# A change to a kernel

A Trainium2 kernel in Tile for eight cores. Each change is traced through the code before it is run; then its result is given, and at the end why.

## The inputs

From the reference program:

~~~python
kernel_name = 'mk_adj_preln_d1_adj_r2_a31870'
_drawn_inputs = setup_float32
def setup_float32(seed: int=0):
    np.random.seed(seed)
    _w = jnp.asarray
    def _rec_inputs():
        import jax
        import jax.numpy as jnp
        _gk = jax.random.key(0)
        x = -0.001547 + 1.001 * jax.random.normal(jax.random.fold_in(_gk, 1), (1354, 64), jnp.float32)
        _w = (1.0 + jnp.arange(1354, dtype=jnp.float32)) ** (-0.5)
        _w = _w / _w.mean()
        _pij = jnp.clip(0.0118168 * _w[:, None] * _w[None, :], 0.0, 1.0)
        _a = jax.random.uniform(jax.random.fold_in(_gk, 2), (1354, 1354)) < _pij
        _a = jnp.logical_or(_a, jnp.eye(1354, dtype=bool))
        _af = _a.astype(jnp.float32)
        _af = _af * jax.random.uniform(jax.random.fold_in(_gk, 3), (1354, 1354), jnp.float32, 0.05, 1)
        adj = _af
        return (x, adj)
    x, adj = _rec_inputs()
    def _L0_gnn_setup():
        import jax, jax.numpy as jnp
        import numpy as np
        def _laplacian(A):
            d = jnp.sum(A, axis=-1)
            dinv = 1.0 / jnp.sqrt(d)
            return A * dinv[:, None] * dinv[None, :]
        def _poly(A, theta):
            t = jax.nn.sigmoid(theta)
            N = A.shape[-1]
            P = jnp.eye(N, dtype=A.dtype)
            seg = P
            for i in range(theta.shape[0]):
                seg = seg @ A
                P = P + seg * t[i]
            return P
        key = jax.random.key(0)
        k1, k2, k3, k4 = jax.random.split(key, 4)
        N, DIN, DOUT, K_CHEB = (2048, 64, 64, 2)
        return {'x': jax.random.normal(k1, (N, DIN), dtype=jnp.float32), 'A': jax.random.uniform(k2, (N, N), dtype=jnp.float32), 'theta': jax.random.normal(k3, (K_CHEB,), dtype=jnp.float32), 'W': jax.random.normal(k4, (DOUT, DIN), dtype=jnp.float32) / np.float32(np.sqrt(DIN)), 'b': jnp.zeros((DOUT,), dtype=jnp.float32), 'k': 4}
    _L0_gnn_all = _L0_gnn_setup()
    _L0_gnn_in = {k: v for k, v in _L0_gnn_all.items() if k in ('theta', 'W', 'b')}
    del _L0_gnn_all
    return {'x': x, 'adj': adj, 'L0_gnn_theta': _L0_gnn_in['theta'], 'L0_gnn_W': _L0_gnn_in['W'], 'L0_gnn_b': _L0_gnn_in['b']}
def setup_float32(seed=0):
    import zlib
    import numpy as np
    out = dict(_drawn_inputs(seed))
    spreads = {'L0_gnn_b': (0.0, 0.1)}
    factors = {'L0_gnn_theta': 64.0}
    for name, (base, spread) in spreads.items():
        noise = np.random.default_rng([zlib.crc32(name.encode()), seed]).standard_normal(out[name].shape)
        drawn = base * np.exp(spread * noise) if base else spread * noise
        out[name] = jnp.asarray(drawn.astype(out[name].dtype))
    for name, factor in factors.items():
        out[name] = (out[name] * factor).astype(out[name].dtype)
    return out
def setup_inputs():
    return {k: jnp.asarray(v).astype(jnp.bfloat16) for k, v in setup_float32(0).items()}
~~~

## The kernel

This version passes the check below.

~~~python
import numpy as np
import ml_dtypes
import concourse.bass as bass
from concourse import mybir
F32 = mybir.dt.float32
BF = mybir.dt.bfloat16
AL = mybir.AluOpType
AF = mybir.ActivationFunctionType
AX = mybir.AxisListType
N = 1354
NT = 11
B2 = 1018
KP = [128] * 8 + [112] * 3
BC = [512, 512, 330]
ZO = [0, 512, 768, 1024, 1226]
ZW = [512, 256, 256, 202, 128]
NEG = -(1.0 - 2.0 ** -22)
SWD = [256, 256, 224]
def input_shard_spec():
    return {}
def kernel(tc, ins, outs):
    nc = tc.nc
    x, A, theta, W, b = (ins[k] for k in ("x", "adj", "L0_gnn_theta", "L0_gnn_W", "L0_gnn_b"))
    out = outs[0]
    bf = ml_dtypes.bfloat16
    e2 = np.zeros((42, 98 + 336), np.float32)
    for i in range(42):
        e2[i, 98 + 112 * (i // 14) + i % 14] = 1.0
    e2_tab = nc.inline_tensor(e2.astype(bf), name="e2_tab")
    with tc.sbuf_pool(name="sb", bufs=1) as sb, tc.psum_pool(name="ps", bufs=1) as ps, tc.manual_schedule():
        def T(shape, dt, name):
            return sb.tile(shape, dt, name=name)
        def bank(name, tag, dt=F32):
            return ps.tile([128, 512 if dt == F32 else 1024], dt, name=name, tag=tag)
        Ac1 = T([128, N], BF, "Ac1")
        T2f = T([128, N], BF, "T2f")
        At = [T([128, NT, BC[i]], BF, f"At{i}") for i in range(3)]
        IB = T([128, 128], BF, "IB")
        E2 = T([106, 224], BF, "E2")
        SW = T([106, 106], F32, "SW")
        th = T([128, 2], BF, "th")
        t = T([128, 2], F32, "t")
        bb = T([128, 64], BF, "bb")
        Wn = T([64, 64], BF, "Wn")
        xo = T([128, 2, 64], BF, "xo")
        zl = T([128, 128], BF, "zl")
        on = T([128, 128], BF, "on")
        zr = T([128, 512], BF, "zr")
        KD = T([128, NT], F32, "KD")
        V2 = T([128, NT], BF, "V2")
        Q2 = T([128, 3, 2], BF, "Q2")
        QA = T([128, 8, 2], BF, "QA")
        qb2 = T([106, 736], F32, "qb2")
        g = T([128, NT, 64], BF, "g")
        YG1 = T([128, 8, 64], BF, "YG1")
        YG2 = T([112, 3, 64], BF, "YG2")
        own_d = T([128, 2], F32, "own_d")
        d1h = T([128, 3], F32, "d1h")
        eps = T([128, 1], F32, "eps")
        d2s = T([106, 1], F32, "d2s")
        dum = T([128, 1], F32, "dum")
        ee = T([128, 2], F32, "ee")
        nth = T([128, 2], F32, "nth")
        jnk = T([128, N], BF, "jnk")
        jnk2 = T([42, N], BF, "jnk2")
        qb = T([128, N], F32, "qb")
        Z1 = T([128, N + 32], F32, "Z1")
        Z2 = T([106, 736], F32, "Z2")
        def own1(src, c0, c1, i):
            return src[0:1024, c0:c1].rearrange("(p c) d -> p c d", c=8)[:, bass.ds(i, 1), :].rearrange(
                "p c d -> p (c d)")
        def own2(src, c0, c1, i):
            v = src[B2:N, c0:c1].rearrange("(t c p) d -> t c p d", t=3, c=8)
            return v[:, bass.ds(i, 1), :, :].rearrange("t c p d -> t (c p) d")
        def ktile(ap, s):
            if s < 8:
                return ap[:, 0:1024].rearrange("p (a c) -> p c a", c=8)[:, s, :]
            return ap[:, B2 + 112 * (s - 8):B2 + 112 * (s - 7)]
        hist = []
        def dma(depth, out_, in_, eng=None):
            i = (eng or nc.sync).dma_start(out=out_, in_=in_)
            if depth and len(hist) >= depth:
                tc.add_manual_dep(i.ins, hist[-depth].ins.name, mybir.DependencyInfo(
                    mybir.DependencyClass.Sync, mybir.DependencyReason.DATA), reason="pace loads")
            hist.append(i)
        def after(op):
            tc.add_manual_dep(hist[-1].ins, op.ins.name, mybir.DependencyInfo(
                mybir.DependencyClass.Sync, mybir.DependencyReason.DATA), reason="pace loads")
        def load(depth, s0, s1, i, eng=None):
            p = KP[s0]
            c0, c1 = 512 * i, 512 * i + BC[i]
            if s0 < 8:
                src = A[0:1024, c0:c1].rearrange("(a c) d -> a c d", c=8)[:, s0:s1, :]
            else:
                r = B2 + 112 * (s0 - 8)
                src = A[r:r + 112 * (s1 - s0), c0:c1].rearrange("(s a) d -> a s d", a=112)
            dma(depth, At[i][0:p, s0:s1, :], src, eng)
        nc.vector.memset(T2f[32:64, :], 0.0)
        nc.vector.memset(d2s[:], 0.0)
        nc.vector.memset(own_d[:], 1.0)
        nc.gpsimd.memset(zl[:], 0.0)
        nc.gpsimd.memset(zr[:], 0.0)
        nc.gpsimd.dma_start(out=th[:], in_=theta[:].unsqueeze(0).broadcast_to([128, 2]))
        nc.gpsimd.memset(IB[:], 0.0)
        nc.gpsimd.affine_select(out=IB[:], in_=IB[:], compare_op=AL.not_equal, fill=1.0, base=0,
                                pattern=[[-1, 128]], channel_multiplier=1)
        nc.gpsimd.memset(ee[:], float(np.e))
        nc.gpsimd.memset(KD[:, 8:NT], 1.0)
        nc.gpsimd.memset(eps[:], 1e-5)
        nc.gpsimd.memset(dum[:], 1.0)
        nc.vector.memset(Z2[:], 0.0)
        nc.vector.memset(qb2[:], 0.0)
        nc.vector.memset(SW[:], 0.0)
        nc.vector.memset(E2[:], 0.0)
        pidv = nc.vector.partition_id()
        for arm in tc.SwitchCoreId([mybir.EngineType.SP, mybir.EngineType.Pool], n=512):
            me = arm.logical % 8
            nc.gpsimd.dma_start(out=xo[:, 0, :], in_=own1(x, 0, 64, me))
            nc.gpsimd.dma_start(out=xo[0:42, 1, :], in_=own2(x, 0, 64, me))
            nc.sync.dma_start(out=Ac1[:, 0:1024], in_=own1(A, 0, 1024, me))
            nc.sync.dma_start(out=Ac1[:, 1024:N], in_=own1(A, 1024, N, me))
            nc.sync.dma_start(out=T2f[0:42, :], in_=own2(A, 0, N, me))
            for s in range(4):
                load(0, s, s + 1, 0)
            for o, c0, c1 in ((0, 4, 1024), (1020, 1132, N)):
                nc.sync.dma_start(out=T2f[64:106, o:o + c1 - c0], in_=own2(A, c0, c1, me))
            hist.clear()
        with tc.collective(replica_groups=[list(range(8))], sems=7,
                           shared_outs=[KD[:], V2[:], Q2[:], QA[:], g[:], YG1[:], YG2[:]]) as cc:
            sem = cc.sems
            def gather(i, o1, o2, K1, K2, K):
                i1 = cc.remote_dma_broadcast_einops(K1, o1, remote_sem=sem[i], repeat="R p f -> S p R f")
                i2 = cc.remote_dma_broadcast_einops(K2, o2, remote_sem=sem[i],
                                                    repeat="R (t p) f -> S (R p) t f", sizes={"p": 14})
                cc.wait_inc(sem[i], i1 + i2, acquire=[K[:]])
            nc.gpsimd.tensor_scalar(out=nth[:], in0=th[:], scalar1=-1.0, scalar2=88.0, op0=AL.mult, op1=AL.min)
            nc.gpsimd.tensor_tensor(out=nth[:], in0=ee[:], in1=nth[:], op=AL.pow)
            U1 = [bank(f"U1_{i}", f"u1_{i}") for i in range(2)] + [None, bank("U1_2", "u1_2")]
            U2 = [bank(f"U2_{i}", f"u2_{i}") for i in range(3)]
            for u, w in ((U1[0], 512), (U2[0], 256), (U1[1], 512), (U2[1], 256), (U2[2], 256), (U1[3], 512)):
                nc.tensor.matmul(u[:, 0:w], zl[:], zr[:, 0:w], start=True, stop=True, skip_group_check=True)
            def warm(n, w=512, i=3):
                for _ in range(n):
                    nc.tensor.matmul(U1[i][:, 0:w], zl[:], zr[:, 0:w], start=True, stop=True, skip_group_check=True)
            warm(1, 256)
            nc.scalar.activation(dum[:], dum[:], AF.Abs_reciprocal_sqrt)
            AT = T([128, NT, 170], BF, "AT")
            pA = bank("pA0", "A", BF)
            pB = bank("pB0", "B", BF)
            def rowsum(j, src, acc):
                return nc.vector.tensor_scalar(out=j, in0=src, scalar1=1.0, scalar2=0.0, op0=AL.mult, op1=AL.add,
                                        accum_out=acc)
            stt = T([128, 2, 6], F32, "stt")
            mv = T([128, 2, 2], F32, "mv")
            rs = T([128, 2], F32, "rs")
            hh = T([128, 2, 64], BF, "hh")
            hT = T([128, 256], BF, "hT")
            WT = T([128, 64], BF, "WT")
            go = T([128, 2, 64], BF, "go")
            xb = T([128, 2, 64], F32, "xb")
            PO = [128, 42]
            rdo = T([128, 2], F32, "rdo")
            sd = T([128, 2], F32, "sd")
            al = T([128, 2], F32, "al")
            ga = T([128, 2], F32, "ga")
            rowsum(jnk[:, 0:1024], Ac1[:, 0:1024], d1h[:, 0:1])
            r2 = nc.scalar.activation(jnk[:, 1024:N], Ac1[:, 1024:N], AF.Identity, accum_out=d1h[:, 1:2])
            rowsum(jnk2[:], T2f[0:42, :], own_d[0:42, 1:2])
            od = nc.vector.tensor_add(own_d[:, 0:1], d1h[:, 0:1], d1h[:, 1:2])
            load(0, 4, 5, 0)
            after(od)
            for s in range(5, NT):
                load(6, s, s + 1, 0)
            for s0, s1 in ((0, 1), (1, 2), (2, 3), (3, 4), (4, 5), (5, 6), (6, 7), (7, 8), (8, 10), (10, 11)):
                load(6, s0, s1, 1)
            for s0, s1 in ((0, 2), (2, 4), (4, 6), (6, 8), (8, 10), (10, 11)):
                load(5, s0, s1, 2)
            gather(0, own_d[:, 0:1], own_d[0:42, 1:2], KD[:, 0:8].unsqueeze(2), KD[0:112, 8:NT].unsqueeze(2), KD)
            for s in range(8):
                nc.tensor.transpose(pA[:, s * 128:(s + 1) * 128], ktile(Ac1[:], s), IB[:])
            for s in range(NT):
                nc.tensor.transpose(pB[0:KP[s], s * 42:(s + 1) * 42], ktile(T2f[0:42, :], s), IB[0:42, 0:42])
            pC = bank("pC0", "u1_2", BF)
            for s in range(8, NT):
                nc.tensor.transpose(pC[0:112, (s - 8) * 128:(s - 7) * 128], ktile(Ac1[:], s), IB[:])
            def feat(r):
                p = PO[r]
                nc.vector.bn_stats(out=stt[0:p, r, :], in_=xo[0:p, r, :])
                nc.vector.bn_aggr(out=mv[0:p, r, :], in_=stt[0:p, r, :])
                nc.vector.tensor_scalar(out=hh[0:p, r, :], in0=xo[0:p, r, :], scalar1=mv[0:p, r, 0:1], scalar2=0.0,
                                        op0=AL.subtract, op1=AL.max)
            def pre1(i):
                nc.scalar.activation(U1[i][:, 0:ZW[i]], Ac1[:, ZO[i]:ZO[i] + ZW[i]], AF.Identity, scale=t[:, 0:1])
            def pre2(i):
                if i < 2:
                    nc.scalar.activation(
                        U2[i][0:106, 0:256].rearrange("p (a c) -> p a c", c=4),
                        T2f[0:106, 512 * i:512 * i + 512].rearrange("p (a c) -> p a c", c=8)[:, :, 0:4],
                        AF.Identity, scale=t[0:106, 0:1])
                else:
                    nc.scalar.activation(U2[i][0:106, 0:224], T2f[0:106, B2:1242], AF.Identity, scale=t[0:106, 0:1])
            nc.scalar.copy(AT[:, 0:4, 42:170], pA[:, 0:512].rearrange("p (s c) -> p s c", c=128))
            nc.scalar.copy(AT[:, 4:8, 42:170], pA[:, 512:1024].rearrange("p (s c) -> p s c", c=128))
            nc.vector.tensor_scalar_add(nth[:], nth[:], 1.0)
            nc.vector.reciprocal(t[:], nth[:])
            nc.vector.tensor_copy(AT[:, 0:8, 0:42], pB[:, 0:336].rearrange("p (s c) -> p s c", c=42))
            rd = T([128, NT], F32, "rd")
            V1 = T([128, NT], BF, "V1")
            rdt = T([128, NT], F32, "rdt")
            nc.vector.tensor_copy(AT[0:112, 8:NT, 0:42], pB[0:112, 336:462].rearrange("p (s c) -> p s c", c=42))
            nc.scalar.copy(AT[0:112, 8:NT, 42:170], pC[0:112, 0:384].rearrange("p (s c) -> p s c", c=128))
            nc.scalar.activation(V1[:], KD[:], AF.Abs_reciprocal_sqrt)
            nc.vector.reciprocal(rd[:], KD[:])
            nc.vector.reciprocal(rdo[:], own_d[:])
            nc.gpsimd.memset(AT[0:6, 8, :], 0.0)
            nc.gpsimd.tensor_scalar_mul(rdt[:], rd[:], t[:, 1:2])
            def diag(i):
                lo, hi = ((0, 64), (64, 96), (96, 128))[i]
                v = U1[i][:, 0:ZW[i]].rearrange("p (a c) -> p a c", c=8)[lo:hi, :, bass.ds(pidv, 1)].rearrange(
                    "p a c -> p (a c)")
                nc.vector.scalar_tensor_tensor(out=v, in0=IB[lo:hi, lo:hi], scalar=own_d[lo:hi, 0:1], in1=v,
                                               op0=AL.mult, op1=AL.add)
            warm(2, i=1)
            def matvec(V, nm, tag):
                s_ = bank(nm, tag)
                for c, o in ((0, 42), (1, 0)):
                    for s in range(NT):
                        p = KP[s]
                        nc.tensor.matmul(s_[:, c:c + 1], AT[0:p, s, o:o + 128], V[0:p, s:s + 1],
                                         start=(s == 0), stop=(s == NT - 1))
                return s_
            L = T([128, NT, 170], BF, "L")
            def lscale(s, eng, two=False):
                p = KP[s]
                if two:
                    eng.tensor_scalar(out=L[0:p, s, :], in0=AT[0:p, s, :], scalar1=rd[0:p, s:s + 1],
                                      scalar2=t[0:p, 1:2], op0=AL.mult, op1=AL.mult)
                elif eng is nc.scalar:
                    nc.scalar.activation(L[0:p, s, :], AT[0:p, s, :], AF.Identity, scale=rdt[0:p, s:s + 1])
                else:
                    eng.tensor_scalar_mul(L[0:p, s, :], AT[0:p, s, :], rdt[0:p, s:s + 1])
            def main1(i, ks):
                for s in ks:
                    nc.tensor.matmul(U1[i][:, 0:ZW[i]], L[0:KP[s], s, 42:170],
                                     At[ZO[i] // 512][0:KP[s], s, ZO[i] % 512:ZO[i] % 512 + ZW[i]],
                                     start=False, stop=(s == NT - 1), skip_group_check=True)
            def main2(i, ks):
                for s in ks:
                    p = KP[s]
                    kw = dict(start=False, stop=(s == NT - 1), skip_group_check=True)
                    if i < 2:
                        v = At[i][0:p, s, :].rearrange("p (a c) -> p a c", c=8)
                        nc.tensor.matmul(U2[i][0:42, 0:256], L[0:p, s, 0:42], v[:, :, 0:4], **kw)
                        nc.tensor.matmul(U2[i][64:106, 0:256], L[0:p, s, 0:42], v[:, :, 4:8], **kw)
                    else:
                        nc.tensor.matmul(U2[i][0:42, 6:168], L[0:p, s, 0:42], At[2][0:p, s, 0:162], **kw)
                        nc.tensor.matmul(U2[i][64:106, 56:224], L[0:p, s, 0:42], At[2][0:p, s, 162:330], **kw)
            pre1(0)
            lscale(0, nc.vector, True)
            lscale(1, nc.vector, True)
            mv1 = matvec(V1, "mv1", "B")
            lscale(2, nc.vector)
            Vo = T([128, 2], BF, "Vo")
            be = T([128, 2], F32, "be")
            nc.vector.tensor_mul(Vo[:], mv1[:, 0:2], rdo[:])
            gather(1, Vo[:, 0:1], Vo[0:42, 1:2], V2[:, 0:8].unsqueeze(2), V2[0:112, 8:NT].unsqueeze(2), V2)
            for s, e in ((3, 1), (4, 0), (5, 0), (6, 1)):
                lscale(s, nc.scalar if e else nc.vector)
            main1(0, range(0, 7))
            nc.gpsimd.dma_start(out=Wn[:], in_=W[:, :])
            nc.gpsimd.dma_start(out=d2s[64:106, :], in_=own_d[0:42, 1:2])
            pidg = nc.gpsimd.partition_id()
            for o, a, c in ((0, 0, 0), (64, 168, 56)):
                nc.gpsimd.dma_start(out=E2[o:o + 42, c:c + 168], in_=e2_tab[:, bass.ds(98 + a - pidg * 14, 168)])
            nc.gpsimd.tensor_copy(SW[0:42, 64:106], IB[0:42, 0:42])
            nc.gpsimd.tensor_copy(SW[64:106, 0:42], IB[64:106, 64:106])
            nc.gpsimd.dma_start(out=bb[:], in_=b[:].unsqueeze(0).broadcast_to([128, 64]))
            for s, e in ((7, 0), (8, 0), (9, 1), (10, 0)):
                lscale(s, nc.scalar if e else nc.vector)
            nc.scalar.activation(sd[:], own_d[:], AF.Abs_reciprocal_sqrt)
            nc.vector.tensor_mul(sd[:], sd[:], own_d[:])
            nc.vector.tensor_scalar_mul(ga[:], sd[:], t[:, 0:1])
            nc.vector.tensor_scalar_mul(al[:], sd[:], t[:, 1:2])
            nc.vector.tensor_mul(be[:], mv1[:, 0:2], ga[:])
            nc.vector.tensor_add(be[:], be[:], own_d[:])
            pre1(1)
            pre2(0)
            diag(1)
            nc.vector.tensor_copy(d2s[0:42, :], own_d[0:42, 1:2])
            feat(0)
            nc.vector.memset(hT[:], 0.0)
            nc.vector.memset(WT[:], 0.0)
            mv2 = matvec(V2, "mv2", "A")
            qo = T([128, 2], F32, "qo")
            Qo = T([128, 2, 2], BF, "Qo")
            for r in range(2):
                nc.scalar.activation(qo[:, r:r + 1], mv2[:, r:r + 1], AF.Abs_reciprocal_sqrt, scale=al[:, r:r + 1],
                                     bias=be[:, r:r + 1])
                with nc.allow_low_precision("high part of a two-part value"):
                    nc.vector.tensor_copy(Qo[:, r, 0:1], qo[:, r:r + 1])
                nc.vector.tensor_sub(Qo[:, r, 1:2], qo[:, r:r + 1], Qo[:, r, 0:1])
            inc = cc.remote_dma_broadcast_einops(QA[:], Qo[:, 0, :], remote_sem=sem[2], repeat="R p f -> S p R f")
            cc.wait_inc(sem[2], inc, acquire=[QA[:]])
            inc = cc.remote_dma_broadcast_einops(Q2[0:112, :, :], Qo[0:42, 1, :], remote_sem=sem[6],
                                                 repeat="R (t p) f -> S (R p) t f", sizes={"p": 14})
            cc.wait_inc(sem[6], inc, acquire=[Q2[:]])
            pre2(1)
            main1(0, range(7, NT))
            pre2(2)
            feat(1)
            nc.vector.memset(on[:], 1.0)
            nc.vector.scalar_tensor_tensor(out=U2[2][0:106, 0:224], in0=E2[:], scalar=d2s[:], in1=U2[2][0:106, 0:224],
                                           op0=AL.mult, op1=AL.add)
            diag(0)
            def qcopy(i, pq):
                nc.scalar.copy(qb[:, 512 * i:512 * i + BC[i]], pq[:, 0:BC[i]])
                c0 = 256 * i
                if i < 2:
                    v = qb[:, 512 * i:512 * i + 512].rearrange("p (a c) -> p a c", c=8)
                    for lo, c in ((0, 0), (64, 4)):
                        nc.gpsimd.tensor_copy(qb2[lo:lo + 42, c0:c0 + 256].rearrange("p (a c) -> p a c", c=4),
                                              v[lo:lo + 42, :, c:c + 4])
                else:
                    nc.gpsimd.tensor_copy(qb2[0:42, c0 + 6:c0 + 168], qb[0:42, 1024:1186])
                    nc.gpsimd.tensor_copy(qb2[64:106, c0 + 56:c0 + 224], qb[64:106, 1186:N])
            def expand01():
                pq = [bank("pq0", "A"), bank("pq1", "B")]
                for s in range(8):
                    for h in range(2):
                        for i in range(2):
                            r = slice(64 * i, 64 * i + 64)
                            nc.tensor.matmul(pq[i][:].rearrange("p (a c) -> p c a", c=8)[:, s, :],
                                             QA[r, s, h:h + 1].broadcast_to([64, 128]), IB[r, r],
                                             start=(h == 0), stop=(h == 1))
                return pq
            def expand2(tag):
                pq = bank("pq2", tag)
                for s in range(8, NT):
                    a = 6 if s == 8 else 0
                    c = B2 + 112 * (s - 8) + a - 1024
                    for h in range(2):
                        nc.tensor.matmul(pq[:, c:c + 112 - a], Q2[0:112, s - 8, h:h + 1].broadcast_to([112, 128]),
                                         IB[0:112, a:112], start=(h == 0), stop=(h == 1))
                return pq
            c2 = T([106, 48], F32, "c2")
            m2 = c2[:, 0:24].rearrange("p (a b) -> p a b", b=8)
            f1 = T([128, 8], F32, "f1")
            f2 = T([106, 8], F32, "f2")
            def zmul1(i):
                c0, c1 = ZO[i], ZO[i] + ZW[i]
                nc.vector.tensor_mul(Z1[:, c0:c1], U1[i][:, 0:ZW[i]], qb[:, c0:c1])
            def zmax1(i):
                nc.vector.max(out=Z1[:, N + 8 * i:N + 8 * i + 8], in_=Z1[:, ZO[i]:ZO[i] + ZW[i]])
            def zmul2(i):
                c0, w = 256 * i, SWD[i]
                nc.vector.tensor_mul(Z2[:, c0:c0 + w], U2[i][0:106, 0:w], qb2[:, c0:c0 + w])
            def zmax2(i):
                nc.vector.max(out=m2[:, i, :], in_=Z2[:, 256 * i:256 * i + SWD[i]])
            M1 = T([128, N], BF, "M1")
            M2 = T([106, 736], BF, "M2")
            MT1 = T([128, NT, 128], BF, "MT1")
            MT2 = T([128, 6, 106], BF, "MT2")
            R2 = T([106, 736], BF, "R2")
            D2 = T([106, 106], BF, "D2")
            R1 = T([128, 336], BF, "R1")
            S1 = T([128, 336], BF, "S1")
            D1 = T([128, 128], BF, "D1")
            nf1 = T([128, 1], F32, "nf1")
            nf2 = T([106, 1], F32, "nf2")
            def mask(Mt, Zt, f, c0, c1):
                nc.vector.scalar_tensor_tensor(out=Mt[:, c0:c1], in0=Zt[:, c0:c1], scalar=f[:, 3:4],
                                               in1=Zt[:, c0:c1], op0=AL.is_ge, op1=AL.mult)
            main2(0, range(0, NT))
            pf = bank("pf", "u1_2", BF)
            nc.tensor.transpose(pf[0:64, 0:128], hh[:, 0, :], IB[:])
            nc.tensor.transpose(pf[0:64, 128:170], hh[0:42, 1, :], IB[0:42, 0:42])
            nc.tensor.transpose(pf[0:64, 192:256], Wn[:], IB[0:64, 0:64])
            nc.scalar.copy(hT[0:64, 0:170], pf[0:64, 0:170])
            nc.scalar.copy(WT[0:64, :], pf[0:64, 192:256])
            for r in range(2):
                nc.scalar.activation(rs[0:PO[r], r:r + 1], mv[0:PO[r], r, 1:2], AF.Abs_reciprocal_sqrt, bias=eps[0:PO[r], :])
            pq = expand01()
            qcopy(0, pq[0])
            qcopy(1, pq[1])
            zmul1(0)
            zmul2(0)
            zmax1(0)
            zmax2(0)
            main2(1, range(0, NT))
            pg = bank("pg", "u1_2")
            nc.tensor.matmul(pg[:, 0:64], hT[:, 0:128], WT[:], start=True, stop=True)
            nc.tensor.matmul(pg[:, 64:128], hT[:, 128:256], WT[:], start=True, stop=True)
            pq2 = expand2("A")
            nc.scalar.activation(go[:, 0, :], pg[:, 0:64], AF.Identity, scale=rs[:, 0:1])
            nc.scalar.activation(go[0:42, 1, :], pg[0:42, 64:128], AF.Identity, scale=rs[0:42, 1:2])
            qcopy(2, pq2)
            gather(3, go[:, 0, :], go[0:42, 1, :], g[:, 0:8, :], g[0:112, 8:NT, :], g)
            U1[2] = bank("U1_1b", "u2_0")
            pre1(2)
            diag(2)
            zmul2(1)
            zmax2(1)
            U1.append(bank("U1_3", "u2_1"))
            main1(1, range(NT))
            U1[3] = bank("U1_2b", "u1_2")
            warm(1, ZW[3])
            zmul1(1)
            pre1(3)
            pre1(4)
            nc.gpsimd.tensor_tensor(out=xb[:, 0, :], in0=xo[:, 0, :], in1=bb[:], op=AL.add)
            nc.gpsimd.tensor_tensor(out=xb[0:42, 1, :], in0=xo[0:42, 1, :], in1=bb[0:42], op=AL.add)
            nc.gpsimd.memset(g[0:6, 8, :], 0.0)
            main2(2, range(NT))
            zmul2(2)
            zmax2(2)
            zmax1(1)
            main1(2, range(0, 9))
            s_ = bank("sw", "B")
            nc.tensor.matmul(s_[0:106, 0:24], SW[:], c2[:, 0:24], start=True, stop=True)
            main1(2, range(9, NT))
            nc.vector.tensor_copy(c2[:, 24:48], s_[0:106, 0:24])
            nc.vector.max(out=f2[:], in_=c2[:])
            zmul1(2)
            nc.gpsimd.tensor_scalar_mul(nf2[:], f2[:, 3:4], NEG)
            nc.gpsimd.tensor_scalar(out=M2[:, 512:736], in0=Z2[:, 512:736], scalar1=f2[:, 3:4], scalar2=f2[:, 3:4],
                                    op0=AL.is_ge, op1=AL.mult)
            nc.gpsimd.tensor_scalar(out=D2[:], in0=IB[0:106, 0:106], scalar1=f2[:, 3:4], scalar2=0.5, op0=AL.mult,
                                    op1=AL.mult)
            nc.scalar.activation(R2[:], Z2[:], AF.Relu, bias=nf2[:])
            nc.scalar.activation(M2[:, 0:512], Z2[:, 0:512], AF.Sign, bias=nf2[:])
            zmax1(2)
            def rs_trans(pm, ks, D, n, ones, parts=(0, 1)):
                q = len(ks)
                o = pm[:, 0:q * 128].rearrange("p (s c) -> p s c", c=128)[:, :, 0:n]
                if ones and 0 in parts:
                    nc.tensor.matmul(o, on[0:n, :], D[:].unsqueeze(1).broadcast_to([n, q, n]), start=True, stop=False,
                                     skip_group_check=True)
                for h in parts:
                    for j, (a, b, p) in enumerate(ks):
                        nc.tensor.matmul(o[0:p, j, :], (a, b)[h], (IB, D)[h][0:n, 0:n],
                                         start=(not ones and h == 0 and j == 0), stop=(h == 1), skip_group_check=True)
            pms = []
            def mtrans2():
                for lo, hi, tag in ((4, 6, "u2_2"), (0, 2, "A"), (2, 4, "u1_0")):
                    pm = bank(f"pm2_{lo}", tag)
                    ks = []
                    for k in range(lo, hi):
                        if k < 4:
                            v = [X[:, 0:512].rearrange("p (a c) -> p c a", c=4)[:, k, :] for X in (R2, M2)]
                        else:
                            v = [X[:, 512 + 112 * (k - 4):624 + 112 * (k - 4)] for X in (R2, M2)]
                        ks.append((v[0], v[1], 128 if k < 4 else 112))
                    rs_trans(pm, ks, D2 if lo < 4 else IB, 106, lo < 4)
                    pms.append(pm)
            def mevac2(h):
                lo, hi, p = ((4, 6, 112), (0, 2, 128), (2, 4, 128))[h]
                nc.scalar.copy(MT2[0:p, lo:hi, :],
                               pms[h][0:p, 0:(hi - lo) * 128].rearrange("p (s c) -> p s c", c=128)[:, :, 0:106])
            main1(3, range(0, NT))
            main1(4, range(0, NT))
            zmul1(3)
            zmax1(3)
            mtrans2()
            mevac2(0)
            zmul1(4)
            nc.vector.max(out=f1[:], in_=Z1[:, ZO[4]:N + 32])
            def mask1(k0, k1):
                if k0 == 8:
                    nc.vector.scalar_tensor_tensor(out=M1[:, 1024:N], in0=Z1[:, 1024:N], scalar=f1[:, 3:4],
                                                   in1=Z1[:, 1024:N], op0=AL.is_ge, op1=AL.mult)
                    return
                z = Z1[:, 0:1024].rearrange("p (a c) -> p a c", c=8)[:, :, k0:k1]
                m = M1[:, 0:1024].rearrange("p (a c) -> p a c", c=8)[:, :, k0:k1]
                nc.vector.scalar_tensor_tensor(out=m, in0=z, scalar=f1[:, 3:4], in1=z, op0=AL.is_ge, op1=AL.mult)
            y1 = bank("y1", "B")
            y2 = bank("y2", "u1_1")
            prods = [(4, 0, 8), (4, 64, 9), (5, 0, 9), (5, 64, 10)]
            prods += [(k, o, k + (4 if o else 0)) for k in range(4) for o in (0, 64)]
            yo1 = T([128, 64], BF, "yo1")
            yo2 = T([42, 64], BF, "yo2")
            yt2 = T([42, 64], F32, "yt2")
            first1 = [True]
            def ymm1(ss, last=False):
                for s in ss:
                    nc.tensor.matmul(y1[:, 0:64], MT1[0:KP[s], s, :], g[0:KP[s], s, :], start=first1[0],
                                     stop=(last and s == ss[-1]))
                    first1[0] = False
            def trans1(tag, ss):
                pm = bank(f"pm1_{ss[0]}", tag, BF)
                for k, s in enumerate(ss):
                    nc.tensor.transpose(pm[0:KP[s], k * 128:(k + 1) * 128], ktile(M1[:], s), IB[:])
                return pm
            def evac1(pm, ss, eng):
                p = KP[ss[0]]
                d, v = MT1[0:p, ss[0]:ss[-1] + 1, :], pm[0:p, 0:len(ss) * 128].rearrange("p (s c) -> p s c", c=128)
                if eng is nc.scalar:
                    nc.scalar.copy(d, v)
                else:
                    nc.vector.tensor_copy(d, v)
            nc.gpsimd.tensor_scalar(out=S1[:], in0=Z1[:, B2:N], scalar1=f1[:, 3:4], scalar2=None, op0=AL.is_ge)
            mask1(0, 3)
            mask1(3, 6)
            mask1(6, 8)
            mevac2(1)
            nc.scalar.activation(nf1[:], f1[:, 3:4], AF.Identity, scale=-1.0)
            mevac2(2)
            nc.scalar.activation(R1[:], Z1[:, B2:N], AF.Relu, bias=nf1[:])
            nc.scalar.activation(D1[:], IB[:], AF.Identity, scale=f1[:, 3:4])
            for k, (c, o, s) in enumerate(prods):
                nc.tensor.matmul(y2[0:42, 0:64], MT2[0:KP[s], c, o:o + 42], g[0:KP[s], s, :], start=(k == 0),
                                 stop=(k == len(prods) - 1))
            pmA = trans1("u2_0", (0, 1, 2))
            evac1(pmA, (0, 1, 2), nc.scalar)
            nc.scalar.activation(yt2[:], y2[0:42, 0:64], AF.Identity, scale=qo[0:42, 1:2])
            pm = bank("pm1_8", "u1_2")
            kc = [(R1[:, 112 * k:112 * k + 112], S1[:, 112 * k:112 * k + 112], 112) for k in range(3)]
            rs_trans(pm, kc, D1, 128, False, (0,))
            pmB = trans1("u2_1", (3, 4, 5))
            evac1(pmB, (3, 4, 5), nc.vector)
            rs_trans(pm, kc, D1, 128, False, (1,))
            nc.scalar.copy(MT1[0:112, 8:NT, :], pm[0:112, 0:384].rearrange("p (s c) -> p s c", c=128))
            pmC = trans1("A", (6, 7))
            evac1(pmC, (6, 7), nc.vector)
            nc.gpsimd.tensor_tensor(out=yo2[:], in0=yt2[:], in1=xb[0:42, 1, :], op=AL.add)
            i2 = cc.remote_dma_broadcast_einops(YG2[:], yo2[:], remote_sem=sem[4],
                                                repeat="R (t p) f -> S (R p) t f", sizes={"p": 14})
            ymm1((0, 1, 2))
            ymm1((3, 4, 5))
            ymm1((8, 9, 10))
            ymm1((6, 7), True)
            nc.vector.scalar_tensor_tensor(out=yo1[:], in0=y1[:, 0:64], scalar=qo[:, 0:1], in1=xb[:, 0, :],
                                           op0=AL.mult, op1=AL.add)
            i1 = cc.remote_dma_broadcast_einops(YG1[:], yo1[:], remote_sem=sem[5], repeat="R p f -> S p R f")
            cc.wait_inc(sem[4], i2, acquire=[YG2[:]])
            cc.wait_inc(sem[5], i1, acquire=[YG1[:]])
        nc.scalar.dma_start(out=out[1130:N, :].rearrange("(t p) d -> p t d", p=112), in_=YG2[:, 1:3, :])
        nc.scalar.dma_start(out=out[1024:1130, :], in_=YG2[6:112, 0, :])
        nc.sync.dma_start(out=out[0:1024, :].rearrange("(p c) d -> p c d", c=8), in_=YG1[:])
~~~

## The check

Each version is built for the chip and then run in the instruction-level simulator with its race detector on. The run must end, and the outputs must be finite and agree with the reference within bounds. A version can fail by a data race, a semaphore race, a deadlock, NaN or inf, wrong values, a read of memory that it has not written, or a refusal by the build. The simulator fills memory that was never written with NaN and refuses most reads of bytes that still belong to an earlier tile. Tile gives a tile its slot at its first write; tiles of one tag take their slots in the order in which the code first writes them, while other ready work may be reordered; a deadlock over slots is found when the kernel is built.

## Change 1, to the kernel above

~~~diff
--- before.py
+++ after.py
@@ -167,22 +167,22 @@
             r2 = nc.scalar.activation(jnk[:, 1024:N], Ac1[:, 1024:N], AF.Identity, accum_out=d1h[:, 1:2])
             rowsum(jnk2[:], T2f[0:42, :], own_d[0:42, 1:2])
             od = nc.vector.tensor_add(own_d[:, 0:1], d1h[:, 0:1], d1h[:, 1:2])
+            gather(0, own_d[:, 0:1], own_d[0:42, 1:2], KD[:, 0:8].unsqueeze(2), KD[0:112, 8:NT].unsqueeze(2), KD)
+            for s in range(8):
+                nc.tensor.transpose(pA[:, s * 128:(s + 1) * 128], ktile(Ac1[:], s), IB[:])
+            pC = bank("pC0", "u1_2", BF)
+            for s in range(8, NT):
+                nc.tensor.transpose(pC[0:112, (s - 8) * 128:(s - 7) * 128], ktile(Ac1[:], s), IB[:])
+            tb = [nc.tensor.transpose(pB[0:KP[s], s * 42:(s + 1) * 42], ktile(T2f[0:42, :], s), IB[0:42, 0:42])
+                  for s in range(NT)]
             load(0, 4, 5, 0)
-            after(od)
+            after(tb[2])
             for s in range(5, NT):
                 load(6, s, s + 1, 0)
             for s0, s1 in ((0, 1), (1, 2), (2, 3), (3, 4), (4, 5), (5, 6), (6, 7), (7, 8), (8, 10), (10, 11)):
                 load(6, s0, s1, 1)
             for s0, s1 in ((0, 2), (2, 4), (4, 6), (6, 8), (8, 10), (10, 11)):
                 load(5, s0, s1, 2)
-            gather(0, own_d[:, 0:1], own_d[0:42, 1:2], KD[:, 0:8].unsqueeze(2), KD[0:112, 8:NT].unsqueeze(2), KD)
-            for s in range(8):
-                nc.tensor.transpose(pA[:, s * 128:(s + 1) * 128], ktile(Ac1[:], s), IB[:])
-            for s in range(NT):
-                nc.tensor.transpose(pB[0:KP[s], s * 42:(s + 1) * 42], ktile(T2f[0:42, :], s), IB[0:42, 0:42])
-            pC = bank("pC0", "u1_2", BF)
-            for s in range(8, NT):
-                nc.tensor.transpose(pC[0:112, (s - 8) * 128:(s - 7) * 128], ktile(Ac1[:], s), IB[:])
             def feat(r):
                 p = PO[r]
                 nc.vector.bn_stats(out=stt[0:p, r, :], in_=xo[0:p, r, :])
@@ -287,9 +287,6 @@
             pre2(0)
             diag(1)
             nc.vector.tensor_copy(d2s[0:42, :], own_d[0:42, 1:2])
-            feat(0)
-            nc.vector.memset(hT[:], 0.0)
-            nc.vector.memset(WT[:], 0.0)
             mv2 = matvec(V2, "mv2", "A")
             qo = T([128, 2], F32, "qo")
             Qo = T([128, 2, 2], BF, "Qo")
@@ -307,6 +304,11 @@
             pre2(1)
             main1(0, range(7, NT))
             pre2(2)
+            for r in range(2):
+                nc.scalar.activation(rs[0:PO[r], r:r + 1], mv[0:PO[r], r, 1:2], AF.Abs_reciprocal_sqrt, bias=eps[0:PO[r], :])
+            nc.vector.memset(hT[:], 0.0)
+            nc.vector.memset(WT[:], 0.0)
+            feat(0)
             feat(1)
             nc.vector.memset(on[:], 1.0)
             nc.vector.scalar_tensor_tensor(out=U2[2][0:106, 0:224], in0=E2[:], scalar=d2s[:], in1=U2[2][0:106, 0:224],
@@ -377,9 +379,11 @@
             nc.tensor.transpose(pf[0:64, 192:256], Wn[:], IB[0:64, 0:64])
             nc.scalar.copy(hT[0:64, 0:170], pf[0:64, 0:170])
             nc.scalar.copy(WT[0:64, :], pf[0:64, 192:256])
-            for r in range(2):
-                nc.scalar.activation(rs[0:PO[r], r:r + 1], mv[0:PO[r], r, 1:2], AF.Abs_reciprocal_sqrt, bias=eps[0:PO[r], :])
             pq = expand01()
+            pq2 = expand2("u1_2")
+            pg = pq2[:, 330:458]
+            nc.tensor.matmul(pg[:, 0:64], hT[:, 0:128], WT[:], start=True, stop=True)
+            nc.tensor.matmul(pg[:, 64:128], hT[:, 128:256], WT[:], start=True, stop=True)
             qcopy(0, pq[0])
             qcopy(1, pq[1])
             zmul1(0)
@@ -387,10 +391,6 @@
             zmax1(0)
             zmax2(0)
             main2(1, range(0, NT))
-            pg = bank("pg", "u1_2")
-            nc.tensor.matmul(pg[:, 0:64], hT[:, 0:128], WT[:], start=True, stop=True)
-            nc.tensor.matmul(pg[:, 64:128], hT[:, 128:256], WT[:], start=True, stop=True)
-            pq2 = expand2("A")
             nc.scalar.activation(go[:, 0, :], pg[:, 0:64], AF.Identity, scale=rs[:, 0:1])
             nc.scalar.activation(go[0:42, 1, :], pg[0:42, 64:128], AF.Identity, scale=rs[0:42, 1:2])
             qcopy(2, pq2)
~~~

### Trace

1. Hunks in diff order.
 - Hunk 1: `gather(0, ...)` and the transposes into `pA`, `pC`, `pB` move ahead of `load(0, 4, 5, 0)`. `pC` is now filled before `pB`, and `after(od)` becomes `after(tb[2])`. Touched: tags A, B, u1_2, `sem[0]`, `At`.
 - Hunk 2: `feat(0)` and the memsets of `hT` and `WT` leave their place before `matvec(V2, ...)`.
 - Hunk 3: the two `rs` activations, the two memsets and `feat(0)` enter after `pre2(2)`, before `feat(1)`.
 - Hunk 4: the `rs` loop leaves the place after the `WT` copy. `expand2("u1_2")` comes early, and `pg` becomes `pq2[:, 330:458]`.
 - Hunk 5: the separate `pg` bank and `expand2("A")` go.

2. Hunk 1, pacing. Can the load wait on something that waits on the load? `tb[2]` reads `T2f[0:42, :]`, `IB` and writes `pB`. `T2f` is loaded in the core arm; `IB` is made on GpSimd. None of these needs `At[0]` slice 4. `after` uses `hist[-1]`, which is that load, because `hist.clear()` ended the arm and `load(0, 4, 5, 0)` appended one entry. Then s=5..9 make the list 6 long, so depth 6 first bites at s=10, against s=4's load. The edge points backward only; closed.

3. Hunk 1, banks. Is `pC` in u1_2 safe? Its predecessor there is `U1[3]`, whose writes are the zero matmuls and `warm(1, 256)`, all earlier on the tensor queue. Nothing between names `U1[3]`; `warm(2, i=1)` uses u1_1. Widths: `pA` 8*128=1024 bf16, `pB` 11*42=462, `pC` 3*128=384, each within 2 KiB. The transposes do not read `KD`, so moving the gather relative to the loads adds no need for a load; closed.

4. Hunk 4, `expand2("u1_2")`. Do the columns of `pg` meet the expansion? s=8 gives c=1018+6-1024=0, width 106; s=9 gives c=106, width 112; s=10 gives c=218, ending at 330. `pg` holds 330 to 458, inside 512. The `pg` matmuls use `start=True` in the same bank, and the Trainium skill's PSUM page says that first matmul clears written-bits over the whole 2 KiB bank, not data. Every h=0/h=1 pair of the expansion has ended by then, and each `pg` group is one matmul, so no open sum is lost.

5. Tag order on u1_2: `pf`, `pq2`, then `U1_2b`. `pf` is last read by `nc.scalar.copy(WT[0:64, :], ...)`, which is written before `expand01()`. `pq2` is last read by `go` and `qcopy(2, pq2)`, both before `warm(1, ZW[3])` first writes `U1_2b`. Tag A now goes from `pq0` to `pm2_0`, after `qcopy(0, pq[0])`. No cycle appears; closed.

6. Hunk 3, `hT` and `WT`. Are the memsets ahead of the copies from `pf`? Both memsets stand after `pre2(2)`; the copies into `hT[0:64, 0:170]` and `WT[0:64, :]` come after `main2(0, ...)`. `hh` rows 0..127 of r=0 come from `feat(0)` and rows 0..41 of r=1 from `feat(1)`, both before the `pf` transposes. Closed.

7. Hunk 3, `rs`. Who writes `mv` before
 `nc.scalar.activation(rs[0:PO[r], r:r + 1], mv[0:PO[r], r, 1:2], AF.Abs_reciprocal_sqrt, bias=eps[0:PO[r], :])`?
 The only writer of `mv` is `nc.vector.bn_aggr(out=mv[0:p, r, :], ...)` inside `feat`. `feat(0)` used to be called before `matvec(V2, ...)`; that call is gone. The new calls `feat(0)` and `feat(1)` both come after the `rs` loop. Defining `feat` earlier runs nothing. For r=0 the read covers partitions 0..127 of `mv[:, 0, 1]`; for r=1, partitions 0..41 of `mv[:, 1, 1]`. No memset names `mv`.

8. Could the scheduler put `feat` first? Dependencies are tracked from the order of the code, so the later `bn_aggr` is a write after the `rs` read: it would wait for the read, not feed it. The block also sits under `tc.manual_schedule()`. The read therefore precedes the first write on every schedule, and `mv` has not even received its slot through a write. `eps` is written by `memset(eps[:], 1e-5)` and is sound.

9. Consequence. The bytes are unwritten and NaN-filled. Had the run gone on, `rs` would be NaN, scale `go`, be gathered into `g` and reach `y1` and `y2`. The offending read itself comes first.

10. Weighing: pacing, bank sharing and the slice of `pq2` all close. The moved `rs` loop reads `mv` ahead of its sole writer, certainly and on all cores. The forecast is a failure as a read of never-written memory, with NaN as its downstream face.

Verdict before the run: it reads memory that it has not written, or goes out of bounds (chance of passing: 3 in 100).

### Result

The version read memory that it had not written, or went out of bounds.

~~~text
concourse.bass_interp.WorkerFailure: Worker process crashed during simulation: 1 (exit code 1), 2 (exit code 1), 3 (exit code 1), 4 (exit code 1), 5 (exit code 1), 8 (exit code 1)
Worker 1 raised RuntimeError: Attempt to read data for sbuf tensor mv_5814 (id: 44) accessed memory that's uninitialized
(The other workers' errors are in this exception's `raised`, and on stderr.)
~~~

## Trying a fix

Step 7 found this fault: Worker 1's message names `mv_5814` (id: 44), the tile `mv` read by the moved `rs` loop. The repair must give `feat(0)` and `feat(1)` first; placing the loop just after them keeps it ahead of `pf`, as hunk 3 intended.

~~~diff
--- before.py
+++ after.py
@@ -305,10 +305,10 @@
             main1(0, range(7, NT))
             pre2(2)
-            for r in range(2):
-                nc.scalar.activation(rs[0:PO[r], r:r + 1], mv[0:PO[r], r, 1:2], AF.Abs_reciprocal_sqrt, bias=eps[0:PO[r], :])
             nc.vector.memset(hT[:], 0.0)
             nc.vector.memset(WT[:], 0.0)
             feat(0)
             feat(1)
+            for r in range(2):
+                nc.scalar.activation(rs[0:PO[r], r:r + 1], mv[0:PO[r], r, 1:2], AF.Abs_reciprocal_sqrt, bias=eps[0:PO[r], :])
             nc.vector.memset(on[:], 1.0)
             nc.vector.scalar_tensor_tensor(out=U2[2][0:106, 0:224], in0=E2[:], scalar=d2s[:], in1=U2[2][0:106, 0:224],
~~~

Both `bn_aggr` writes now precede the two reads, and they depend only on `xo`, so the new wait of the scalar engine on the vector engine closes no cycle. No space or count changes. What remains is a fault the stop hid: the `pg` slice in the bank of `pq2`, or the order of u1_2. Its columns 330 to 458 are disjoint, its groups follow closed ones, and `pf` is read out before `pq2`, so a pass is likely. Chance of passing: 90 in 100.

The patched version passed the check.

The run confirms that the moved loop was the fault, and the patch cures it with only the order that the data needs; the patched version was not run on a chip. It keeps the rest of the change and gives up only the loop's place ahead of the `feat` calls. The old place after the `WT` copy would also serve. The pacing, the order of `pC` and the shared bank of `pg` passed together: the stop had hidden no fault that this check finds, though no hunk is proven alone.

## Why change 1 failed

The deciding rule comes from the code and Tile's dependency tracking: a read waits for writes traced before it, and a later write can only be ordered after the read. Before the change the `rs` loop stood after both `feat` calls, and that order protected it.

A chip would be harmed too (not run): `rs` would be computed from whatever bytes lay in `mv`, and it scales `go`, which goes into `g` and the outputs.

The trace in hindsight. Step 7 decided it by listing the writers of `mv`, and step 8 closed the escape through reordering; both hold. Rechecked: `pB` 462 columns, `pC` 384, expansion columns 0 to 330 with `pg` at 330 to 458, and depth 6 first biting at s=10 on the load of s=4. The patched version keeps the pacing, the `pC` order and `pq2` shared with `pg`; its pass agrees with steps 2 to 6 for the simulator, taken together.

To carry over. When a block that reads a tile, or a call that fills it, is moved, find every remaining writer of that tile and check that the writes that stand before the read in the code cover all the bytes it reads; Tile does not carry a later write back to an earlier read.
